# A change to a kernel

A Trainium2 kernel in raw Bass. Each change is traced through the code before it is run; then its result is given, and at the end why.

## The inputs

From the reference program:

~~~python
kernel_name = 'mk_lm_tower_d1_tok_ids512_r4_e1dd5a'
~~~

The reference program's inputs, by name, type and shape:

~~~text
x: int32 [16, 256]
L0_tok_pos_table: float32 [512, 128]
L0_tok_nest_table: float32 [16, 128]
L0_tok_seg_table: float32 [8, 128]
L0_tok_W: float32 [384, 128]
L0_attn_w_qkv: float32 [1536, 128]
L0_attn_w_out: float32 [128, 512]
L0_attn_b_out: float32 [128]
L0_attn_proj: float32 [64, 64]
L0_ffn_Wg: float32 [128, 8]
L0_ffn_bg: float32 [8]
L0_ffn_W1: float32 [8, 128, 512]
L0_ffn_b1: float32 [8, 512]
L0_ffn_W2: float32 [8, 512, 128]
L0_ffn_b2: float32 [8, 128]
~~~

## The kernel

This version passes the check below. Parts that the changes do not touch are left out, as marked.

~~~python
import struct
from contextlib import ExitStack
import concourse.bass as bass
from concourse import mybir
class Steps:
    def __init__(self, eng, sem):
        self.eng, self.sem, self.count = eng, sem, 0
    def done(self, instruction):
        self.add(instruction)
        self.wait()
    def add(self, instruction):
        instruction.then_inc(self.sem, 1)
# ... lines 13 to 16 left out
    def wait(self):
        self.eng.wait_ge(self.sem, self.count)
# ... lines 19 to 28 left out
def wait(eng, sem, count):
    if not isinstance(count, int) or count > 0:
        eng.wait_ge(sem, count)
def lm_tower_kernel(nc, x, pos_table, nest_table, seg_table, tok_w, w_qkv, w_out, b_out, proj,
# ... lines 33 to 41 left out
    B, S = x.shape
# ... lines 43 to 45 left out
    TILES = B * S // P
# ... lines 47 to 54 left out
    TOP = 2
# ... lines 56 to 60 left out
    CHOICES = TOP * B * S
# ... lines 62 to 71 left out
    HALF = SEQS // 2
# ... lines 73 to 82 left out
    assert TOP * EARLY_SEQS * S // P - E + 1 >= EARLY
    SUMMED = 2 * EARLY_SEQS
    SUMMED_BY = TOP * EARLY_SEQS * S // P + E
# ... lines 86 to 89 left out
    def live(n, count=SEQS):
        return not isinstance(n, int) or 0 <= n < count
# ... lines 92 to 135 left out
    with ctx:
# ... lines 137 to 143 left out
        before = sb("before", [P, P], bf16)
# ... lines 145 to 147 left out
        token_at = sb("token_at", [P, TILES - SUMMED, P])
# ... lines 149 to 161 left out
        token_id = sb("token_id", [P, TILES])
# ... lines 163 to 221 left out
        h = sb("h", [P, TILES, DX])
# ... lines 223 to 230 left out
        chosen = sb("chosen", [P, 2, TOP, E])
        chosen_at = sb("chosen_at", [P, 2, TOP, E])
# ... lines 233 to 235 left out
        row_id = sb("row_id", [P, 3, 2, TOP], i32)
# ... lines 237 to 273 left out
        Y_LAST = (TILES - SUMMED) // Y_TILES
        Y_SUMS = SUMMED // Y_TILES
        SUM_FROM, SUM_EVERY, SUM_EARLY = SUMMED_BY + 5, 2, 3
        y_sum = sb("y_sum", [P, TOP, SUMMED, D])
        y_last = y_sum[:, :, 0:TILES - SUMMED, :]
# ... lines 279 to 358 left out
        s_slots = [sem(f"rows_in_slots{a}") for a in range(2)]
# ... lines 360 to 394 left out
        y_at = [y_dram[k * B * S:(k + 1) * B * S, :].rearrange("(p t) d -> p t d", p=P) for k in range(TOP)]
# ... lines 396 to 398 left out
        def read_sum(eng, n):
# ... lines 400 to 405 left out
            for k in range(TOP):
# ... lines 407 to 410 left out
        def zero_last(eng):
            for k in range(TOP):
                eng.dma_start(y_at[k][:, SUMMED:TILES, :], y_last[:, 0, :, :]).then_inc(s_y_zero, 16)
# ... lines 414 to 430 left out
        def _(sp):
# ... lines 432 to 469 left out
            for a in range(2):
                sp.wait_ge(s_slots[a], 16 * 2 * TOP * EARLY_SEQS // 2)
# ... lines 472 to 493 left out
            for a in range(2):
                sp.wait_ge(s_late[a], 16 * 2 * TOP * (SEQS - EARLY_SEQS) // 2)
# ... lines 496 to 503 left out
        def _(pool):
# ... lines 505 to 548 left out
            nc.gpsimd.iota(token_id[:, :], [[1, TILES]], base=0, channel_multiplier=TILES,
                           allow_small_or_imprecise_dtypes=True)
            nc.gpsimd.iota(token_at[:, :, :], [[1, TILES - SUMMED], [TILES, P]], base=SUMMED, channel_multiplier=0,
# ... lines 552 to 606 left out
            def scatter(p, a, first=0, last=2 * TOP, changed=None):
# ... lines 608 to 615 left out
                for j, k in [(n // TOP, n % TOP) for n in range(first, last)]:
                    nc.gpsimd.indirect_dma_start(
                        slots_dram[:, :], bass.IndirectOffsetOnAxis(row_id[:, place_of(p, a), j, k:k + 1], 0),
                        rows[:, place_of(p, a), j, :], None)\
                        .then_inc(s_late[a] if p >= EARLY_SEQS else s_slots[a], 16)
            def sequence(p, a, half):
# ... lines 622 to 634 left out
            def place_y(n, a, i, experts):
                if not live(n, PLACED):
                    return
                if isinstance(n, int) and n == EARLY - 1:
                    pool.wait_ge(s_y_zero, 16 * TOP)
# ... lines 640 to 652 left out
            for n in range(2 * TOP):
# ... lines 654 to 657 left out
            for n in range(2 * TOP):
# ... lines 659 to 663 left out
        def _(act):
# ... lines 665 to 669 left out
            act.dma_start(out_rows[:, :], w_out[:, :]).then_inc(s_att_w, 16)
            act.dma_start(gate_w[:, :], w_gate[:, :]).then_inc(s_gate_w, 16)
            act.dma_start(gate_b[:, :], b_gate.rearrange("(o d) -> o d", o=1).to_broadcast([P, E])).then_inc(s_gate_w, 16)
            act.dma_start(bias_col[:, :], b_out.rearrange("(d o) -> d o", o=1)).then_inc(s_gate_w, 16)
            def table_mid(n):
                act.wait_ge(s_tab_one, n + 1)
                nc.scalar.activation(qkv_table[0:2 * SLOT, n, :], rest_one[:, n, :], ACT.Copy).then_inc(s_tab_mid, 1)
            def table_low(n):
                act.wait_ge(s_tab_two, n + 1)
                nc.scalar.activation(qkv_table[0:SLOT, n, :], rest_two[:, n, :], ACT.Copy).then_inc(s_tab_out, 1)
            act.wait_ge(s_t1, 1)
            nc.scalar.activation(rows_T[:, :], ps_q[:, 0:2 * P + 2 * TR], ACT.Copy).then_inc(s_t1c, 1)
            act.wait_ge(s_t1, 2)
            nc.scalar.activation(proj_T[:, :], ps_k[:, 0:P], ACT.Copy).then_inc(s_t1c, 1)
            act.wait_ge(s_zT, 1)
            nc.scalar.activation(zT[:, :], ps_ln[:, 0:TR + 2 * P], ACT.Copy).then_inc(s_zTc, 1)
            act.wait_ge(s_gate_p, 1)
            nc.scalar.activation(gate_c[:, :], ps_k[:, 0:E], ACT.Copy).then_inc(s_gate_c, 1)
            act.wait_ge(s_wT, 1)
            nc.scalar.activation(w_in[:, 0, :], ps_out[:, 0, :], ACT.Copy, scale=DH ** -0.5).then_inc(s_w_in, 1)
            act.wait_ge(s_wT, 2)
            nc.scalar.activation(w_in[:, 1, :], ps_out[:, 1, :], ACT.Copy).then_inc(s_w_in, 1)
            act.wait_ge(s_tab, 1)
            nc.scalar.activation(qkv_table[:, 0, :], ps_oy[0:TR, :], ACT.Copy).then_inc(s_tab_hi, 1)
            act.wait_ge(s_wT, 3)
            nc.scalar.activation(w_in[:, 2, :], ps_v[:, :], ACT.Copy).then_inc(s_w_in, 1)
            act.wait_ge(s_tab, 2)
            nc.scalar.activation(qkv_table[:, 1, :], ps_qT[0:TR, :], ACT.Copy).then_inc(s_tab_hi, 1)
            table_mid(0)
            table_mid(1)
            table_low(0)
            table_low(1)
            act.wait_ge(s_tab, 3)
            nc.scalar.activation(qkv_table[:, 2, :], ps_out[0:TR, 0, :], ACT.Copy).then_inc(s_tab_hi, 1)
            table_mid(2)
            act.wait_ge(s_out_T, 1)
            nc.scalar.activation(out_w[:, :, 0:D], ps_qT[:, :], ACT.Copy).then_inc(s_out_w, 1)
            nc.scalar.activation(out_w[:, :, D:DX], ps_oy[:, 0:HC * E].rearrange("p (c e) -> p c e", c=HC), ACT.Copy)\
                .then_inc(s_out_w, 1)
            def k_exp(t, b, a):
                act.wait_ge(s_ks, t + 1)
                nc.scalar.activation(k_prime[:, a, :], k_prime[:, a, :], ACT.Exp, scale=rstd[:, b, a:a + 1])\
                    .then_inc(s_kp, 1)
            def v_copy(t, p, b, a):
                act.wait_ge(s_v, t + 1)
                wait(act, s_c, t - 1)
                act.wait_ge(s_norm, p + 1)
                nc.scalar.activation(v_ones[:, a, :, 0:DH], ps_v[:, :].rearrange("p (h d) -> p h d", h=HEADS),
                                     ACT.Copy, scale=rstd[:, b, a:a + 1]).then_inc(s_vo, 1)
            def qT_exp(t, a):
                act.wait_ge(s_qT, t + 1)
                wait(act, s_o, t - 1)
                nc.scalar.activation(qT[:, a, :, :], ps_qT[:, :], ACT.Exp).then_inc(s_qTr, 1)
            def context_copy(t, a):
                act.wait_ge(s_c, t + 1)
                nc.scalar.activation(context[0:DH, a, :, 0, :], ps_ctx[0:DH], ACT.Copy)
                nc.scalar.activation(context[DH:P, a, :, 1, :], ps_ctx[DH:P], ACT.Copy).then_inc(s_cr, 1)
            def oT_copy(t, a):
                act.wait_ge(s_oT, t + 1)
                nc.scalar.activation(oT[:, a, :, :], ps_oy[:, :], ACT.Copy).then_inc(s_oTr, 1)
            def y_copy(t):
                act.wait_ge(s_y, t + 1)
                nc.scalar.activation(h[:, t, :], ps_oy[:, 0:DX], ACT.Copy).then_inc(s_h2, 1)
            def normalize_second(p, a):
                act.wait_ge(s_shift, p + 1)
                for k in range(2):
                    last = nc.scalar.activation(rows[:, place_of(p, a), k, 0:D], h[:, 2 * p + k, 0:D], ACT.Identity, bias=shift2[:, 1 - a, k:k + 1],
                                                scale=rstd[:, 1 - a, 2 + k:3 + k])
                last.then_inc(s_xhat2, 1)
            def exps_of(p, a):
                act.wait_ge(s_below, p + 1)
                at = place_of(p, a)
                for k in range(2):
                    nc.scalar.activation(rows[:, at, k, D:D + E], below[:, k, :], ACT.Exp,
                                         accum_out=rows[:, at, k, WEIGHT_AT:WEIGHT_AT + 1])
                nc.scalar.activation(rows[:, at, :, SECOND_AT], below_second[:, :], ACT.Exp).then_inc(s_exps, 1)
            def row_places(p, a):
                act.wait_ge(s_mask, p + 1)
                for k in range(2):
                    last = nc.scalar.activation(rows[:, place_of(p, a), k, PLACE_AT:ROW], chosen[:, k, 1, :], ACT.Identity,
# ... lines 750 to 787 stand in the diff
            row_places(SEQS - 3, 1)
            act.wait_ge(s_b1, 1)
            nc.scalar.activation(b1_T[:, :], ps_b1, ACT.Copy).then_inc(s_b1r, 1)
            act.wait_ge(s_b1r, 1)
            def slot_tile(n, a, i, experts):
                if live(n + 1, FTILES):
                    act.wait_ge(s_sT, n + 2)
                    nc.scalar.activation(sT[:, (a + 1) % 2, :], ps_slot[:, 0:P], ACT.Copy).then_inc(s_sTr, 1)
                if live(n, FTILES):
                    act.wait_ge(s_up[0], n + 1)
                    wait(act, s_down, n - 1)
                    for c in BLOCKS[0]:
                        last = nc.scalar.activation(hT[:, a % 2, c, :], ps_up[a % 2][0][:, c * P:c * P + P], ACT.Relu,
                                                    bias=b1_T[:, bass.ds(experts[0] * FC + c, 1)])
                    last.then_inc(s_hid[0], 1)
                if live(n - 2, FTILES):
                    b = (a - 2) % RING
                    act.wait_ge(s_yb, n - 1)
                    if live(n - 2 - RING, FTILES):
                        act.wait_ge(s_placed[b], 16 * (i if b == a - 2 else i - 1))
                    nc.scalar.activation(y[:, b, :], y_biased[:, b % 2, :], ACT.Copy,
                                         scale=slot_w[:, b, :]).then_inc(s_yr, 1)
            act.wait_ge(s_groups, 1)
            early = EarlyTiles(act, slot_tile, group_experts, s_groups)
            early.load()
            oT_copy(TILES - 1, 1)
            early.until(1)
            y_copy(TILES - 1)
            early.until(2)
            act.wait_ge(s_late[0], 16 * 2 * TOP)
            normalize_second(SEQS - 2, 0)
            early.until(7)
            exps_of(SEQS - 2, 0)
            row_places(SEQS - 2, 0)
            early.until(8)
            normalize_second(SEQS - 1, 1)
            early.until(14)
            exps_of(SEQS - 1, 1)
            row_places(SEQS - 1, 1)
            early.rest()
            slot_tiles(act, slot_tile, groups=group_experts)
            read_last(act, 1)
            write_last(act, 0)
        @block.vector
        def _(dve):
            step = Steps(dve, s_vec)
            nc.vector.memset(idle[:, :], 0.0).then_inc(s_idle, 1)
            step.done(nc.vector.memset(zeros[:, :], 0.0))
            dve.wait_ge(s_tok, 16)
            step.done(nc.vector.tensor_scalar(other[:, :], tokens[:, :], 39990, None, ALU.is_gt))
            step.done(nc.vector.tensor_tensor_scan(seg_count[:, :], other[:, :], zeros[:, :], 0.0, ALU.add, ALU.add))
            step.done(nc.vector.tensor_scalar(seg_int[:, :], seg_count[:, :], NSEG - 1, None, ALU.bitwise_and))
            nc.vector.tensor_scalar(segments[:, :], seg_int[:, :], float(NNEST), None, ALU.add).then_inc(s_ids, 1)
            step.done(nc.vector.tensor_scalar(fall[:, :], tokens[:, :], 40, None, ALU.is_equal))
            for code, op in ((123, ALU.add), (91, ALU.add), (41, ALU.subtract), (125, ALU.add), (93, ALU.add)):
                step.done(nc.vector.scalar_tensor_tensor(fall[:, :], tokens[:, :], code, fall[:, :], ALU.is_equal, op))
            dve.wait_ge(s_tok_w, 16)
            step.done(nc.vector.tensor_reduce(tok_sum[:, :], tok_rows[:, :, :], AX.X, ALU.add))
            step.done(nc.vector.tensor_scalar(tok_mean[:, :], tok_sum[:, :], 1.0 / D, None, ALU.mult))
            nc.vector.tensor_tensor(tok_c[:, :, :], tok_rows[:, :, :], tok_mean[:, :, None].to_broadcast([P, 3, D]),
                                    ALU.subtract).then_inc(s_tok_c, 1)
            step.done(nc.vector.tensor_tensor_scan(depth[:, :], fall[:, :], zeros[:, :], 0.0, ALU.add, ALU.add))
            step.done(nc.vector.tensor_tensor_scan(ceiling[:, :], depth[:, :], zeros[:, :], 0.0, ALU.max, ALU.max))
            step.done(nc.vector.tensor_tensor(depth[:, :], ceiling[:, :], depth[:, :], ALU.subtract))
            nc.vector.tensor_scalar(nesting[:, :], depth[:, :], float(NNEST - 1), 0.0, ALU.min, ALU.max)\
                .then_inc(s_ids, 1)
            def split_table(parts, whole, one, two):
                step.done(nc.vector.tensor_copy(parts, whole))
                step.done(nc.vector.tensor_tensor(one, whole[0:2 * SLOT], parts[0:2 * SLOT], ALU.subtract))
                step.done(nc.vector.tensor_copy(parts[0:2 * SLOT], one))
                step.done(nc.vector.tensor_tensor(two, one[0:SLOT], parts[0:SLOT], ALU.subtract))
                return nc.vector.tensor_copy(parts[0:SLOT], two)
            def rest_of_qkv(n, whole):
                dve.wait_ge(s_tab_hi, n + 1)
                nc.vector.tensor_tensor(rest_one[:, n, :], whole[0:2 * SLOT], qkv_table[0:2 * SLOT, n, :], ALU.subtract)\
                    .then_inc(s_tab_one, 1)
            def last_rest_of_qkv(n):
                dve.wait_ge(s_tab_mid, n + 1)
                nc.vector.tensor_tensor(rest_two[:, n, :], rest_one[0:SLOT, n, :], qkv_table[0:SLOT, n, :], ALU.subtract)\
                    .then_inc(s_tab_two, 1)
# ... lines 868 to 894 left out
            def embed(p, a):
                dve.wait_ge(s_emb, p + 1)
                half = 0 if p < HALF else 1
                nc.vector.tensor_tensor(h[:, 2 * p:2 * p + 2, :], ps_ln[:, 0:2 * DX].rearrange("p (a d) -> p a d", a=2),
                                        pos_part[:, half:half + 1, :].to_broadcast([P, 2, DX]), ALU.add).then_inc(s_h, 1)
# ... lines 900 to 942 left out
            def choose(p):
                wait(dve, s_row_at, p)
                return step.add(nc.vector.tensor_tensor(
                    chosen[:, :, :, :], expert_id[:, None, None, :].to_broadcast([P, 2, TOP, E]),
                    top_id[:, :, 0:TOP, None].to_broadcast([P, 2, TOP, E]), ALU.is_equal))
# ... lines 948 to 957 left out
            def rows_of_choices():
                return step.add(nc.vector.tensor_tensor(chosen_at[:, :, :, :], chosen[:, :, :, :],
                                                 row_at[:, :, None, :].to_broadcast([P, 2, TOP, E]), ALU.mult))
            def give_rows(p, a):
                nc.vector.tensor_reduce(row_id[:, place_of(p, a), :, :], chosen_at[:, :, :, :], AX.X, ALU.max).then_inc(s_id, 1)
            def even(p, a):
                t = 2 * p
                more, q_more, choice = live(t + 1, TILES), live(t + 2, TILES), live(p - 3)
# ... lines 966 to 1003 left out
            def odd(p, a):
                t = 2 * p + 1
                more, q_more = live(t + 1, TILES), live(t + 2, TILES)
# ... lines 1007 to 1168 left out
            def sequence(p, a, half):
# ... lines 1170 to 1192 left out
            def slot_tile(n, a, i, experts):
# ... lines 1194 to 1222 left out
                if isinstance(n, int) and n >= SUM_FROM and (n - SUM_FROM) % SUM_EVERY == 0:
                    add = (n - SUM_FROM) // SUM_EVERY
                    if add < TOP * SUM_EARLY:
                        add_y(add // TOP, add % TOP)
# ... lines 1227 to 1233 left out
            def add_y(c, k):
                if k == 0:
                    dve.wait_ge(s_read[c], 16 * TOP)
# ... lines 1237 to 1245 left out
            dve.wait_ge(s_h2, TILES)
# ... lines 1247 to 1290 left out
            for k in range(TOP):
# ... lines 1292 to 1298 left out
            for c in range(Y_LAST):
                at = slice(c * Y_TILES, c * Y_TILES + Y_TILES)
                dve.wait_ge(s_back[c], 16 * TOP)
# ... lines 1302 to 1307 left out
        def _(pe):
# ... lines 1309 to 1375 left out
                if live(p - 5):
                    pe.wait_ge(s_rankr, p - 4)
                else:
                    wait(pe, s_h, p)
                for j in range(2):
                    last = nc.tensor.matmul(ps_ln[:, j * DX:j * DX + DX], one_hot[:, a, P + j * P:2 * P + j * P],
                                            table[:, :], start=True, stop=True)
                last.then_inc(s_emb, 1)
            def product(n, ps, t, a, j, out_sem):
                if t == B:
                    position_product(n, 1, ps[:, :], False)
                last = t % B == B - 1
                nc.tensor.matmul(ps[:, :], change[:, a, j * P:j * P + P], qkv_table[:, n, :], start=False, stop=last, skip_group_check=True)\
                    .then_inc(out_sem, 1)
            def q_product(t, p, a, j):
                pe.wait_ge(s_change, p + 1)
                wait(pe, s_qs, t)
                if t == 0:
                    pe.wait_ge(s_tab_out, 1)
                product(0, ps_q, t, a, j, s_q)
            def k_product(t, a, j):
                wait(pe, s_ks, t)
                if t == 0:
                    pe.wait_ge(s_tab_out, 2)
                product(1, ps_k, t, a, j, s_k)
            def v_product(t, a, j):
                wait(pe, s_vo, t)
                if t == 0:
                    pe.wait_ge(s_tab_out, 3)
                product(2, ps_v, t, a, j, s_v)
            def q_transpose(t, a):
                pe.wait_ge(s_qs, t + 1)
                if t == 0:
                    pe.wait_ge(s_out_w, 2)
                wait(pe, s_cr, t)
                for c in range(HC):
                    last = nc.tensor.transpose(ps_qT[:, c * P:c * P + P], q_prime[:, a, c * P:c * P + P], idn)
                last.then_inc(s_qT, 1)
            def context_product(t, a):
                pe.wait_ge(s_kp, t + 1)
                pe.wait_ge(s_vo, t + 1)
                pe.wait_ge(s_qTr, t + 1)
                for n in range(HEADS):
                    r = DH * (n % 2)
                    last = nc.tensor.matmul(ps_ctx[r:r + DH, n // 2, :], k_prime[:, a, n * DH:n * DH + DH],
                                            v_ones[:, a, n, :], start=True, stop=True)
                last.then_inc(s_c, 1)
            def out_product(t, a):
                wait(pe, s_or, t)
                for r in range(2):
                    nc.tensor.matmul(heads[:, r, :, DH], part_ones[:, :], eps_parts[:, :], start=True, stop=False,
                                     skip_group_check=True)
                pe.wait_ge(s_cr, t + 1)
                for c in range(HC):
                    at = c % 2 * 2 * (DH + 1)
                    last = nc.tensor.matmul(ps_out[:, c // 2, at:at + 2 * (DH + 1)], qT[:, a, c, :],
                                            context[:, a, c, :, :].rearrange("p r d -> p (r d)"), start=False,
                                            stop=(c % 2 == 1), skip_group_check=True)
                last.then_inc(s_o, 1)
            def o_transpose(t, a):
                pe.wait_ge(s_or, t + 1)
                wait(pe, s_h2, t)
                for c in range(HC):
                    last = nc.tensor.transpose(ps_oy[:, c * P:c * P + P], heads_out[:, a, c * P:c * P + P], idn)
                last.then_inc(s_oT, 1)
            def y_product(t, a):
                pe.wait_ge(s_oTr, t + 1)
                nc.tensor.matmul(ps_oy[:, 0:DX], idn, h[:, t, :], start=True, stop=False)
                nc.tensor.matmul(ps_oy[:, 0:D], part_ones[:, :], bias_table[:, :], start=False, stop=False)
                for c in range(HC):
                    last = nc.tensor.matmul(ps_oy[:, 0:DX], oT[:, a, c, :], out_w[:, c, :], start=False, stop=(c == HC - 1))
                last.then_inc(s_y, 1)
            def rank_product(p):
                pe.wait_ge(s_mask, p + 1)
                nc.tensor.matmul(ps_ln[:, 0:E], before[:, :], mask[:, 0, :], start=True, stop=True)
                nc.tensor.matmul(ps_ln[:, E:2 * E], before[:, :], mask[:, 1, :], start=True, stop=False)
                nc.tensor.matmul(ps_ln[:, E:2 * E], ones[:, :], mask[:, 0, :], start=False, stop=True)
                nc.tensor.matmul(ps_ln[:, 2 * E:3 * E], ones[:, :], mask[:, 0, :], start=True, stop=False)
                nc.tensor.matmul(ps_ln[:, 2 * E:3 * E], ones[:, :], mask[:, 1, :], start=False, stop=True)\
                    .then_inc(s_rank, 1)
# ... lines 1456 to 1462 stand in the diff
                        q_product(t + 2, p + 1, 1 - a, j)
                    if j == 1 and live(p + 2):
                        embed(p + 2, a)
# ... lines 1466 to 1480 stand in the diff
            def slot_tile(n, a, i, experts):
                if live(n + 1, FTILES):
                    b = (a + 1) % RING
                    pe.wait_ge(s_slot[b], 16 * (i + 1 if b == a + 1 else i + 2))
                    wait(pe, s_sTr, n + 1)
                    nc.tensor.transpose(ps_slot[:, 0:P], slot_rows[:, b, 0:D], idn).then_inc(s_sT, 1)
                if live(n, FTILES):
                    pe.wait_ge(s_sTr, n + 1)
                    pe.wait_ge(s_w1, n + 1)
                    for half in range(2):
                        wait(pe, s_hid[half], n - 1)
                        for c in BLOCKS[half]:
                            at = (c - BLOCKS[half][0]) * P
                            last = nc.tensor.matmul(ps_up[a % 2][half][:, at:at + P], w1_tile[:, a % 3, c * P:c * P + P],
                                                    sT[:, a % 2, :], start=True, stop=True)
                        last.then_inc(s_up[half], 1)
                if live(n - 1, FTILES):
                    b = (a - 1) % 2
                    for half in range(2):
                        pe.wait_ge(s_hid[half], n)
                    pe.wait_ge(s_w2, n)
                    wait(pe, s_yb, n - 2)
                    for c in range(FC):
                        last = nc.tensor.matmul(ps_y[b][:, 0:D], hT[:, b, c, :], w2_tile[:, (a - 1) % 3, c * D:c * D + D],
                                                start=(c == 0), stop=(c == FC - 1))
                    last.then_inc(s_down, 1)
            def join(i):
                n = PLACED + i
                pe.wait_ge(s_spread, i + 1)
                pe.wait_ge(s_yr, n + 1)
                for t in range(TILES - SUMMED):
                    last = nc.tensor.matmul(ps_joined[t // Y_TILES][:, t % Y_TILES * D:t % Y_TILES * D + D], spread[i][:, t, :],
                                            y[:, n % RING, :], start=(i == 0 and t % Y_TILES == 0),
                                            stop=(i == JOINED - 1 and t % Y_TILES == Y_TILES - 1), skip_group_check=True)
                    if i == JOINED - 1 and t % Y_TILES == Y_TILES - 1:
                        last.then_inc(s_joined, 1)
            pe.wait_ge(s_b1_w, 16)
            nc.tensor.transpose(ps_b1, b1_rows[:, :], ident[0:E * FC, 0:E * FC]).then_inc(s_b1, 1)
            early = EarlyTiles(pe, slot_tile)
            early.load()
            o_transpose(TILES - 1, 1)
            early.until(0)
            pe.wait_ge(s_b1r, 1)
            early.until(1)
            y_product(TILES - 1, 1)
            rank_product(SEQS - 3)
            pe.wait_ge(s_h2, TILES)
            early.until(8)
            rank_product(SEQS - 2)
            early.until(15)
            rank_product(SEQS - 1)
            early.rest()
            slot_tiles(pe, slot_tile)
            for i in range(JOINED):
                join(i)
_INS = ['x', 'L0_tok_pos_table', 'L0_tok_nest_table', 'L0_tok_seg_table', 'L0_tok_W', 'L0_attn_w_qkv',
        'L0_attn_w_out', 'L0_attn_b_out', 'L0_attn_proj', 'L0_ffn_Wg', 'L0_ffn_bg', 'L0_ffn_W1', 'L0_ffn_b1',
        'L0_ffn_W2', 'L0_ffn_b2']
_OUT = (16, 256, 128)
def kernel(**inputs):
    import numpy as _np
    import concourse.bacc as _bacc
    from concourse import mybir as _mybir
    from concourse.bass_utils import run_bass_kernel_spmd as _run
    nc = _bacc.Bacc("TRN2", target_bir_lowering=False, num_devices=1)
    arrays, args = {}, []
    for name in _INS:
        a = _np.ascontiguousarray(inputs[name])
        arrays[f"in_{name}"] = a
        args.append(nc.dram_tensor(f"in_{name}", a.shape, _mybir.dt.from_np(a.dtype), kind="ExternalInput").ap())
    args.append(nc.dram_tensor("out", _OUT, _mybir.dt.float32, kind="ExternalOutput").ap())
    lm_tower_kernel(nc, *args)
    r = _run(nc, [arrays], core_ids=[0])
    return r.results[0]["out"]
~~~

## The check

Each version is built for the chip and then run in the instruction-level simulator with its race detector on. The run must end, and the outputs must be finite and agree with the reference within bounds. A version can fail by a data race, a semaphore race, a deadlock, NaN or inf, wrong values, a read of memory that it has not written, or a refusal by the build. The simulator fills memory that was never written with NaN and refuses most reads of bytes that still belong to an earlier tile.

## Change 1, to the kernel above

~~~diff
--- before.py
+++ after.py
@@ -750,38 +750,29 @@
                                                 bias=token_id[:, 2 * p + k:2 * p + k + 1], scale=float(B * S))
                 last.then_inc(s_row_at, 1)
             def sequence(p, a, half):
-                t = 2 * p
-                if live(p):
-                    context_copy(t, 0)
-                if live(t + 1, TILES):
-                    v_copy(t + 1, p, a, 1)
-                if live(p - 3):
-                    exps_of(p - 3, 1 - a)
-                if live(t - 1, TILES):
-                    oT_copy(t - 1, 1)
-                if live(t + 1, TILES):
-                    k_exp(t + 1, a, 1)
-                    qT_exp(t + 1, 1)
-                if live(p - 3):
-                    row_places(p - 3, 1 - a)
-                if live(t - 1, TILES):
-                    y_copy(t - 1)
-                if live(p - 2):
-                    wait(act, s_slots[a], 16 * 2 * TOP * (half - 1))
-                    normalize_second(p - 2, a)
-                if live(p):
-                    context_copy(t + 1, 1)
-                if p == -1:
-                    table_low(2)
-                if live(t + 2, TILES):
-                    v_copy(t + 2, p + 1, 1 - a, 0)
-                if live(t, TILES):
-                    oT_copy(t, 0)
-                if live(t + 2, TILES):
-                    k_exp(t + 2, 1 - a, 0)
-                    qT_exp(t + 2, 0)
-                if live(t, TILES):
-                    y_copy(t)
+                for j in range(2):
+                    t = 2 * p + j
+                    if live(p):
+                        context_copy(t, j)
+                    if j == 0 and live(p - 3):
+                        exps_of(p - 3, 1 - a)
+                    if p == -1 and j == 1:
+                        table_low(2)
+                    if live(t - 1, TILES):
+                        oT_copy(t - 1, 1 - j)
+                    if j == 1 and live(p - 2):
+                        wait(act, s_slots[a], 16 * 2 * TOP * (half - 1))
+                        normalize_second(p - 2, a)
+                    if live(t + 1, TILES):
+                        k_exp(t + 1, (p + j) % 2, 1 - j)
+                    if j == 0 and live(p - 3):
+                        row_places(p - 3, 1 - a)
+                    if live(t + 1, TILES):
+                        qT_exp(t + 1, 1 - j)
+                    if live(t + 2, TILES):
+                        v_copy(t + 2, p + 1, 1 - a, j)
+                    if live(t - 1, TILES):
+                        y_copy(t - 1)
             act.wait_ge(s_ones, 3)
             sequences(sequence)
             exps_of(SEQS - 3, 1)
@@ -1456,7 +1447,6 @@
             def sequence(p, a, half):
                 for j in range(2):
                     t = 2 * p + j
-                    na, nj = (a, 1) if j == 0 else (1 - a, 0)
                     if live(p):
                         context_product(t, j)
                     if live(t + 2, TILES):
@@ -1466,15 +1456,15 @@
                     if live(t - 1, TILES):
                         o_transpose(t - 1, 1 - j)
                     if live(t + 2, TILES):
-                        k_product(t + 2, 1 - a, j)
+                        v_product(t + 2, 1 - a, j)
                     if j == 0 and live(p - 3):
                         rank_product(p - 3)
                     if live(p):
                         out_product(t, j)
+                    if live(t + 2, TILES):
+                        k_product(t + 2, 1 - a, j)
                     if live(t + 1, TILES):
                         q_transpose(t + 1, 1 - j)
-                    if live(t + 2, TILES):
-                        v_product(t + 2, 1 - a, j)
                     if live(t - 1, TILES):
                         y_product(t - 1, 1 - j)
             sequences(sequence)
~~~

### Trace

1. The diff, hunk by hunk.
- ACT `sequence`: straight-line order becomes a loop over j with `t = 2 * p + j`. `v_copy` moves from tile t+1 to tile t+2, one step earlier, and sits after `qT_exp`. It touches v_ones, ps_v, s_v, s_c, s_norm, s_vo.
- Same hunk: `table_low(2)` is guarded by `p == -1 and j == 1` (qkv_table, s_tab_two, s_tab_out).
- Same hunk: `k_exp` takes `(p + j) % 2` as its rstd index; `row_places` lies between `k_exp` and `qT_exp`; `oT_copy`, `y_copy` and `normalize_second` are reordered.
- PE `sequence`: the unused `na, nj` go. `v_product(t + 2)` moves up before `rank_product`, and `k_product(t + 2)` moves down after `out_product` (ps_v, ps_k, s_v, s_k, s_tab_out).

2. rstd index. Is it the same half as before? At tile t+1 with j = 0, the old call passed a and the new one passes p % 2. With j = 1 the tile belongs to sequence p+1; the old call passed 1-a and the new one (p+1) % 2. These agree if a is the parity of p. The driver `sequences` is left out, but `half = 0 if p < HALF else 1` and `last = t % B == B - 1` use p and t as Python integers, and for p = -1 the new index at j = 1 is 0. No wrong row follows from the printed lines.

3. v_ones and ps_v reuse, middle trip p = 4, j = 0, t = 8. ACT runs `v_copy(10, 5, 1 - a, 0)`: it waits s_v >= 11, s_c >= 9, s_norm >= 6. The slot v_ones[:, 0] was last read by `context_product(8)`, which is the ninth increment of s_c, so the overwrite is ordered. On PE, `v_product(10)` waits s_vo >= 10, meaning `v_copy(9)` has read ps_v. That copy was issued at ACT j = 1 of p = 3, where t = 7 and t + 2 = 9. The semaphore protects the single ps_v buffer.

4. Semaphore values when context is consumed. `context_product(8)` waits s_kp, s_vo and s_qTr >= 9. In ACT, k_exp(8) and qT_exp(8) are in the step t = 7, and v_copy(8) was in the step t = 6. All are issued before the step t = 8, where ACT itself waits on s_c in `context_copy`. In the middle of the run this order can progress as far as the printed ACT and PE queues show; the DVE order around s_norm is left out.

5. k_product moved below out_product, t = 8. `k_product(10)` waits s_ks >= 10. `out_product(8)` needs s_or >= 8 and s_cr >= 9; the latter comes from `context_copy(8)` at the head of the ACT step, fed by the `context_product(8)` that PE has already issued. No cycle between ACT and PE arises there. Whether DVE produces s_ks and s_or in a matching order cannot be read, because those lines are left out.

6. First trip, p = -1, on ACT. Before `sequences(sequence)`, the printed ACT lines run `table_low(0)` and `table_low(1)`, each giving s_tab_out +1, so it holds at most 2. `table_mid(2)` raises s_tab_mid, not s_tab_out. Then comes the sequence at p = -1.
- j = 0, t = -2: `live(p)` false; `live(p - 3)` false; the table_low guard is false because j is 0; t-1 = -3 and t+1 = -1 are not live; t+2 = 0 is live, so `v_copy(0, 0, 1 - a, 0)` is issued.
- j = 1, t = -1: `table_low(2)`, then k_exp(0), qT_exp(0), v_copy(1).
An earlier trip p = -2, if any, would have t+2 equal to -2 and -1, neither live, and no table_low.

7. What does `v_copy(0)` need? Its first line is `act.wait_ge(s_v, t + 1)`, that is s_v >= 1. The printed increment of s_v is `product(2, ps_v, t, a, j, s_v)` inside `v_product`, and tile 0 is its first.

8. Same trip on PE, j = 0, t = -2: `q_product(0)` waits s_tab_out >= 1, which is met. `embed(1, a)` belongs to j = 1. Next is `v_product(0)`: `wait(pe, s_vo, 0)` does nothing because the count is 0; then `if t == 0: pe.wait_ge(s_tab_out, 3)`. Its matmul reads qkv_table[:, 2, :], whose last split part is written by `table_low(2)`.

9. Can the third increment arrive otherwise? `.then_inc(s_tab_out, 1)` is printed only in `table_low`, called for 0, 1 and 2. The call for 2 now stands behind `v_copy(0)` on ACT. The Trainium skill says that ScalarE's queue is strict FIFO, and the `wait_ge` blocks that engine's stream, so `table_low(2)` cannot overtake. The cycle is: ACT waits s_v >= 1, PE waits s_tab_out >= 3, and the third increment is queued on ACT after its wait.

10. Did the earlier code have the same cycle? There, `if p == -1: table_low(2)` stood directly before `v_copy(t + 2, ...)` for tile 0. ACT issued the third increment first, PE went on to `v_product(0)`, and s_v rose. Moving the copy to j = 0 while the table step is tied to j = 1 reverses that pair. DVE cannot help: its printed `last_rest_of_qkv` raises only s_tab_two.

11. Remaining places. `normalize_second(p - 2, a)` keeps its `wait(act, s_slots[a], ...)` directly before it. It now precedes `y_copy(t)` as before, and its h tiles 2p-4 and 2p-3 are older ones. `y_copy(t - 1)` still follows `oT_copy(t - 1)`, and PE's `y_product` waits s_oTr between them, so ps_oy is not overwritten early. `row_places` before `qT_exp` adds only a wait on s_mask for p-3. No operand changes its memory or engine.

12. Weighing. The cycle of steps 6 to 9 is met in the first sequence trip, depends on no timing, and blocks ACT and PE for ever; nothing found is met earlier. The forecast is a deadlock, with ACT in `v_copy(0)` and PE in `v_product(0)`.

Verdict before the run: it deadlocks (chance of passing: 3 in 100).

### Result

The version deadlocked.

~~~text
DeadlockException: Deadlock detected!
simulate(): machine quiescent with 15 timeline(s) still parked — deadlock:
  Core 0: PE waits for ACT, ACT waits for PE.
  The program has branches, so an instruction said to be still to come may never run.
  Core 0: PE is stuck at I-9446 (Matmult, kernel.py:1379): qkv_tables_split (Sem129) is 2 and must be >= 3. ACT I-2317 (Activation, kernel.py:679) would add 1, but comes 2 instructions after I-2314, where ACT is stuck.
  Core 0: ACT is stuck at I-2314 (EventSemaphore, just before kernel.py:717): v_done (Sem148) is 0 and must be 
~~~

## Trying a fix

Step 9 found this. PE at `v_product(0)` sees qkv_tables_split (`s_tab_out`) at 2, needing 3; ACT at `v_copy(0)` sees v_done (`s_v`) at 0. The message is cut there; the code asks 1. `table_low(2)` must run in the j = 0 step, before that copy.

~~~diff
--- before.py
+++ after.py
@@ -757,5 +757,5 @@
                     if j == 0 and live(p - 3):
                         exps_of(p - 3, 1 - a)
-                    if p == -1 and j == 1:
+                    if p == -1 and j == 0:
                         table_low(2)
                     if live(t - 1, TILES):
~~~

`table_low(2)` now precedes `v_copy(0)` on ACT, so `s_tab_out` can reach 3 and `v_product(0)` can run; the total of three increments is unchanged. The new product order stays. Two risks rest on left-out lines: `s_tab_two` or `s_norm` may come too late, and whatever rewrites `change` may wait on `s_v`, which no longer covers the later `k_product`. A pass is somewhat likelier than not. Chance of passing: 66 in 100.

The patched version passed the check.

The pass confirms that the guard alone cures the cycle; the patched version was not run on a chip. The patch adds no wait and gives up no part of the change. The forecast's two risks rested on left-out lines: both remained unread, and the check reported neither. The order of the products in PE `sequence` passed with the rest but was not tested alone.

## Why change 1 failed

A wait that one engine issues in order can be met only by increments that do not stand behind it on that same stream, directly or through another engine. This follows from the code's own waits and from in-order issue on ACT. The unchanged kernel was protected by `if p == -1:` / `table_low(2)` standing directly before the copy of tile 0.

A chip would hang too (not run): the waits can never be satisfied, which the Trainium skill's page on debugging hangs lists among the usual causes of a hang.

The trace in hindsight. Steps 6 to 9 decided it, with step 10 naming the reversed pair; their counts hold against the message. The result also settles that the wait on `s_tab_two` was not ACT's first block, since ACT never got as far as `table_low(2)`. Steps 2, 4 and 5 left open the driver `sequences` and the DVE order. The patched version keeps the index `(p + j) % 2` and the new order of the products, and its pass bears both out as far as the check reaches, without showing the left-out lines.

To carry over. When a software-pipelined loop is rolled up and a stage moves one step earlier, run the prologue trip by hand: each one-time setup step tied to that trip must still be issued before the first wait on its engine that depends, through another engine, on its increment.
